# A change to a kernel

A Trainium2 kernel in raw Bass. Each change is traced through the code before it is run; then its result is given, and at the end why.

## The inputs

From the reference program:

~~~python
kernel_name = 'mk_adj_resnorm_d2_adj_r2_f76ee5'
~~~

The reference program's inputs, by name, type and shape:

~~~text
x: float32 [16, 512, 128]
adj: float32 [16, 512, 512]
nodemask: float32 [16, 512]
L0_gnn_weight: float32 [5, 128, 128]
L0_gnn_w_ih: float32 [384, 128]
L0_gnn_w_hh: float32 [384, 128]
L0_gnn_b_ih: float32 [384]
L0_gnn_b_hh: float32 [384]
L1_gnn_W1: float32 [5, 128, 256]
L1_gnn_b1: float32 [5, 256]
L1_gnn_W2: float32 [5, 256, 128]
L1_gnn_b2: float32 [5, 128]
L1_gnn_fusion_w: float32 [5]
~~~

## The kernel

This version passes the check below. Parts that the changes do not touch are left out, as marked.

~~~python
from contextlib import ExitStack
from math import e as EULER
import concourse.bass as bass
from concourse import mybir
ALU = mybir.AluOpType
ACT = mybir.ActivationFunctionType
AX_X = mybir.AxisListType.X
F32 = mybir.dt.float32
F16 = mybir.dt.float16
F8 = mybir.dt.float8e4
U32 = mybir.dt.uint32
P = 128
B, N, D = 16, 512, 128
L = 5
NI = N // P
K = B * L
GROUPS = [list(range(25)), [0, 1, 2, 3, 4, 5, 6, 7, 8], [0, 9, 10, 11, 12, 13, 14],
          [6, 7, 8, 12, 13, 14], [3, 4, 5, 9, 10, 11]]
G = len(GROUPS)
HID = 256
NH = HID // P
Q = 4
S = P // Q
NC = B // Q
EPS = 1e-5
WARM_UP = 6
WSCALE = 1024.0
UNSCALE = 1.0 / WSCALE
ROUNDS = [(0, 1, 2, 3),
          (0, 1, 2, 3, 4, 5),
          (0, 1, 2, 3, 5, 4, 6),
          (0, 1, 5, 2, 6, 3, 7, 4),
          (0, 5, 1, 6, 2, 7, 3, 8, 4),
# ... lines 34 to 42 stand in the diff
LAYER = [GRAPH[:t].count(g) for t, g in enumerate(GRAPH)]
STEP_OF = {(g, l): t for t, (g, l) in enumerate(zip(GRAPH, LAYER))}
# ... lines 45 to 51 stand in the diff
SCALED = [t + (3 if b < BY_DMA else 2) for b, t in enumerate(TURNED)]
NEW_LAYER = [LAYER.index(l) for l in range(L)]
assert len(GRAPH) == K and FIRST == sorted(FIRST) and FINAL == sorted(FINAL)
assert all(t - p >= 4 for t, p in enumerate(PREV) if p is not None)
CAST_AT = {4: 5, 5: 6, 6: 11, 7: 15, 8: 19, 9: 23, 10: 27, 11: 36, 12: 46, 13: 49, 14: 51, 15: 53}
LOAD_A_AT = {4: 3, 5: 4, 6: 8, 7: 12, 8: 16, 9: 20, 10: 24, 11: 31, 12: 39, 13: 43, 14: 47, 15: 50}
LOAD_X_AT = {4: 2, 5: 3, 6: 9, 7: 15, 8: 25, 9: 28, 10: 34, 11: 37, 12: 44, 13: 46, 14: 48, 15: 51}
assert all(k > CAST_AT.get(b - 3, 0) + 1 for b, k in LOAD_A_AT.items())
assert all(k > FIRST[b - 3] - 3 for b, k in LOAD_X_AT.items())
assert all(FIRST[b] >= k + 3 for b, k in CAST_AT.items())
TAIL = NC - 1
# ... lines 63 to 69 stand in the diff
BATCH_EA = {n: i + 1 for i, n in enumerate(("selt", "A01", "A2", "B0a", "B0b", "B1a", "B1b", "Sa", "Sb",
# ... lines 71 to 77 stand in the diff
assert BIAS_ROW < S
assert ROWS_OF == [S] + [S // 2] * (G - 1)
COL = [sum(Q * r for r in ROWS_OF[:g]) for g in range(G + 1)]
def batch_stage(k, half):
    for name, at in BATCH_AT.items():
        if at == (k, half):
            return name
    return None
def runs_of(members):
    runs = []
    for m in members:
        if runs and runs[-1][-1] == m - 1:
            runs[-1].append(m)
        else:
            runs.append([m])
    return runs
def graph_net_kernel(nc, x, adj, nodemask, weight, w_ih, w_hh, b_ih, b_hh, W1, b1, W2, b2, fusion_w, out):
    ctx = ExitStack()
    with ctx:
        def sb(name, shape, dt):
            return ctx.enter_context(nc.sbuf_tensor(name, shape, dt))
        def pb(name, shape):
            return ctx.enter_context(nc.psum_tensor(name, shape, F32))
        def sem(name):
            return ctx.enter_context(nc.semaphore(name))
        A8 = sb("A8", [P, B, NI, N], F8)
        HT = sb("HT", [P, B, 2, N], F16)
        H = sb("H", [P, B, N], F32)
        AS = sb("AS", [P, 3, NI, N], F32)
# ... lines 107 to 109 left out
        AG = sb("AG", [P, 2, 2, N], F16)
        Y = sb("Y", [P, 4, NI, D], F32)
        YM = sb("YM", [P, NI, D], F32)
        R = sb("R", [P, N], F32)
        Z = sb("Z", [P, N], F32)
        T = sb("T", [P, N], F32)
        ZH = sb("ZH", [P, N], F32)
# ... lines 117 to 120 left out
        IDF = sb("IDF", [P, P], F32)
        I32 = sb("I32", [P, S], F32)
        rows_m, rows_i, rows_h, rows_1 = 0, B * NI, B * NI + 3, B * NI + 6
        ROWS = sb("ROWS", [rows_1 + G * NH, P], F32)
        COLS = sb("COLS", [P, rows_1 + G * NH], F32)
        MASK = COLS[:, 0:rows_i].rearrange("p (b i) -> p b i", b=B)
        BI = COLS[:, rows_i:rows_h]
        BH = COLS[:, rows_h:rows_1]
        B1 = COLS[:, rows_1:].rearrange("p (g j) -> p g j", g=G)
# ... lines 130 to 138 left out
        BD = sb("BD", [P, G, NC, Q, S], F32)
        X1 = sb("X1", [P, NC, D], F32)
        CM = sb("CM", [P, G, S], F32)
        CMT = sb("CMT", [P, G, S], F32)
# ... lines 143 to 164 left out
        y_end = G * NC * S
        AM = y_flat[:, 0:y_end].rearrange("p (g c m) -> p g c m", g=G, c=NC)
        AT = y_flat[:, y_end:2 * y_end].rearrange("p (g c m) -> p g c m", g=G, c=NC)
        AB = y_flat[:, 2 * y_end:2 * y_end + NC * S].rearrange("p (c m) -> p c m", c=NC)
        AMF = y_flat[:, 0:y_end].rearrange("p (x m) -> p x m", m=S)
# ... lines 170 to 172 left out
        pR = pb("pR", [P, N])
        pZ = pb("pZ", [P, N])
        pIN = pb("pIN", [P, N])
        pHN = pb("pHN", [P, N])
        pF = pb("pF", [P, N])
        pC = pb("pC", [P, N])
        pA2 = pb("pA2", [P, 2, N])
        as_flat = AS[:, :, :, :].rearrange("p s i n -> p (s i n)")
        XE = as_flat[:, 0:D]
        RE = as_flat[:, D:2 * D]
        ZE = as_flat[:, 2 * D:3 * D]
        TE = as_flat[:, 3 * D:4 * D]
        ZHE = as_flat[:, 4 * D:5 * D]
        HE = as_flat[:, 5 * D:6 * D]
        YE = pA2[:, 0, 0:P]
        AGE = as_flat[:, 7 * D:8 * D].bitcast(F16).rearrange("p (h q n) -> p h q n", h=2, q=Q)
        HP = as_flat[:, 8 * D:9 * D].rearrange("p (q n) -> p q n", q=Q)
        ME = ONE[:, 1:2]
        def as_part(at, n):
            return as_flat[:, 9 * D + at:9 * D + at + n]
        YTB = as_part(0, TAIL * WIDE).rearrange("p (c x) -> p c x", c=TAIL)
        H1B = as_part(720, NH * TAIL * WIDE).rearrange("p (h c x) -> p h c x", h=NH, c=TAIL)
        STB = as_part(2160, TAIL * 2 * P).rearrange("p (c x) -> p c x", c=TAIL)
        S2B = as_part(2928, TAIL * 2 * D).rearrange("p (c j e) -> p c j e", c=TAIL, j=2)
        FUB = as_part(3696, TAIL * D).rearrange("p (c e) -> p c e", c=TAIL)
        BDD = as_part(4080, TAIL * P).rearrange("p (c x) -> p c x", c=TAIL)
        SELT = as_part(4464, P)
        BDA = as_part(2928, TAIL * WIDE).rearrange("p (c x) -> p c x", c=TAIL)
        SEL = as_part(720, P)
        GM = as_part(848, PACK)
        BR = as_part(976, PACK)
        RDB = as_part(0, TAIL * D)
        def packed(t, g):
            return t[:, :, SLOT[g - 1]:SLOT[g]]
        pRE, pZE = [pC[:, i * P:(i + 1) * P] for i in range(2)]
        pHNE, pINE = [pA2[:, 0, i * P:(i + 1) * P] for i in range(2)]
        LAST_BANKS = [pA2[:, 1, :], pC, pA2[:, 0, :], pC, pA2[:, 1, :], pR, pZ]
        MASKP = pF[:, N - B * NI:N].rearrange("p (b i) -> p b i", b=B)
        LAST_PARTS = [slice(0, 3), slice(3, G)]
        FUT = pF[:, 0:D]
        BACK_BANKS = [pF] * (B - 1) + [pHN]
        AGC = pC[:, 0:S]
        ld_x = [sem(f"ld_x{i}") for i in range(3)]
        ld_xr = [sem(f"ld_xr{i}") for i in range(3)]
        ld_a = [sem(f"ld_a{i}") for i in range(3)]
        ld_a0 = [sem(f"ld_a0_{i}") for i in range(NI)]
        ld_wh = sem("ld_wh")
        ld_wi = sem("ld_wi")
        ld_wl = sem("ld_wl")
        ld_r = sem("ld_r")
        ld_c = sem("ld_c")
        ld_f = sem("ld_f")
        ld_g = sem("ld_g")
        st_y = [sem(f"st_y{i}") for i in range(4)]
        st_z = sem("st_z")
        ident = sem("ident")
        consts = sem("consts")
        masks0 = sem("masks0")
        x_t = sem("x_t")
        x_hi = sem("x_hi")
        x_lo = sem("x_lo")
        wh_t = sem("wh_t")
        wh_hi = sem("wh_hi")
        wh_lo = sem("wh_lo")
        wi_t = sem("wi_t")
        wi_v = sem("wi_v")
        wl_t = sem("wl_t")
        wl_v = sem("wl_v")
        wc_mm = sem("wc_mm")
        wc_hi = sem("wc_hi")
# ... lines 243 to 251 left out
        BD_STEPS = 4 + Q
# ... lines 253 to 278 left out
        f_sum = sem("f_sum")
        f_mm = sem("f_mm")
        f_ym = sem("f_ym")
# ... lines 282 to 294 left out
        g_mm = sem("g_mm")
# ... lines 296 to 324 left out
        def _(sp):
# ... lines 326 to 347 left out
            def turn_back(b):
                sp.wait_ge(h_lo, KEPT[FINAL[b]])
# ... lines 350 to 355 left out
            def store_y(b):
                sp.wait_ge(f_on, b + 1)
                if E0 <= b < B - 2:
                    sp.wait_ge(f_dn, b - E0 + 1)
                if b >= B - 2:
                    sp.wait_ge(f_dv, b - B + 3)
                sp.dma_start(out[b, S:P, :], Y[S:P, b % 4, 0, :]).then_inc(st_y[b % 4], 16)
                sp.dma_start(out[b, P:N, :].rearrange("(i p) d -> p i d", p=P),
                             Y[:, b % 4, 1:NI, :]).then_inc(st_y[b % 4], 16)
            def store_z(c):
                sp.wait_ge(g_zo, 1)
                sp.dma_start(out[Q * c:Q * c + Q, 0:S, :], FUB[:, c, :]).then_inc(st_z, 16)
# ... lines 368 to 379 left out
            for t in range(2, K):
                transpose(t)
                for b in range(BY_DMA):
                    if t == FINAL[b] + 4:
                        turn_back(b)
                for b in range(B):
                    if t == FINAL[b] + SCALED[b] + 5:
                        store_y(b)
            for b in range(B - 4):
                if FINAL[b] + SCALED[b] + 5 >= K:
# ... lines 390 to 398 left out
        def _(pool):
# ... lines 400 to 418 left out
            def first_state(t):
                b = GRAPH[t]
                if t < 2:
                    pool.wait_ge(x_hi, t + 1)
                    pool.wait_ge(x_lo, t + 1)
                else:
                    pool.wait_ge(turn[t % 2], 16 * (t // 2))
                g_.tensor_tensor(H[:, b, :], HT[:, b, 0, :], HT[:, b, 1, :], ALU.add).then_inc(hm, 1)
            def kept_share(k):
# ... lines 428 to 434 left out
                g_.tensor_tensor(ZH[:, cs], Z[:, cs], H[:, b, cs], ALU.mult).then_inc(zh_p, 1)
            def halves(b):
# ... lines 437 to 439 left out
                g_.tensor_tensor(YM[:, :, :], y_halves(b)[:, 0], y_halves(b)[:, 1], ALU.add).then_inc(f_sum, 1)
# ... lines 441 to 444 left out
            def residual(b):
                pool.wait_ge(f_ym, b + 1)
# ... lines 447 to 449 left out
                g_.tensor_tensor(Y[:, b % 4, :, :], YM[:, :, :], XR[:, b % 3, :, :], ALU.add).then_inc(f_y, 1)
            def inverse_root(b):
# ... lines 452 to 454 left out
                if b < E0:
                    pool.wait_ge(f_mv, b + 1)
                    g_.tensor_scalar(VE[:, w, 0:NI], MV[:, w, :, 1], 1.0 + EPS, EPS * EPS, ALU.mult, ALU.add)
# ... lines 458 to 461 left out
                    g_.tensor_tensor(VE[:, w, 0:NI], MV[:, w, :, 0], RS[:, w, 0:NI], ALU.mult)
                    g_.tensor_tensor(VE[:, w, NI:NI + 1], MV[:, w, 0:1, 0], RS[:, w, NI:NI + 1], ALU.mult).then_inc(f_sc, 1)
                    pool.wait_ge(f_sc, 3 * b + 3)
                    g_.tensor_scalar(NB[:, w, :], VE[:, w, :], -1.0, None, ALU.mult).then_inc(f_nb, 1)
                    return
                pool.wait_ge(f_var, b - E0 + 1)
# ... lines 468 to 474 left out
            def prepare_batch(k):
# ... lines 476 to 484 left out
                elif k == 56:
                    for g in range(1, G):
                        n, j = len(GROUPS[g]), 0
                        dst = SEL[:, SLOT[g - 1]:SLOT[g]].rearrange("p (q j) -> p q j", q=Q)
                        src = IDF[:, :].rearrange("p (q n) -> p q n", q=Q)
                        for run in runs_of(GROUPS[g]):
                            last = g_.tensor_copy(dst[:, :, j:j + len(run)], src[:, :, run[0]:run[-1] + 1])
                            j += len(run)
                    last.then_inc(g_gp, 1)
                elif k == 58:
                    g_.tensor_copy(BDA[:, :, 0:P].rearrange("p c (q n) -> p c q n", q=Q), BD[:, 0, 0:TAIL, :, :])
                elif 59 <= k < 61:
                    for g in ((1, 2), (3, 4))[k - 59]:
                        j = 0
                        dst = BDA[:, :, P + SLOT[g - 1]:P + SLOT[g]].rearrange("p c (q j) -> p c q j", q=Q)
# ... lines 500 to 507 left out
                elif k == 57:
# ... lines 509 to 525 left out
            def early_messages(k):
                g_.tensor_copy(HP[:, GRAPH[k] - E0, :], H[:, GRAPH[k], 0:S])
                if k == K - 2:
                    g_.tensor_copy(HP[:, Q - 1, :], H[:, B - 1, 0:S])
                pool.wait_ge(ag_lo, k + 1)
                g_.tensor_copy(AGE[:, :, GRAPH[k] - E0, :], AG[:, k % 2, :, 0:S]).then_inc(e_ag, 1)
            def early_share():
                pool.wait_ge(e_z, 1)
                g_.tensor_tensor(ZHE.rearrange("p (q n) -> p q n", q=Q), ZE.rearrange("p (q n) -> p q n", q=Q),
                                 HP, ALU.mult).then_inc(e_zh, 1)
# ... lines 536 to 538 left out
            def normalise(b, blocks):
                w = b % 4
                pool.wait_ge(f_nb, b + 1)
                for i in blocks:
                    last = g_.tensor_scalar(Y[:, w, i, :], Y[:, w, i, :], MV[:, w, i, 0:1], RS[:, w, i:i + 1],
                                            ALU.subtract, ALU.mult)
# ... lines 545 to 550 left out
            def prepare(k):
# ... lines 552 to 554 left out
                elif k == 7:
# ... lines 556 to 558 left out
                elif 8 <= k < 8 + G:
                    g = k - 8
                    if g == 0:
                        pool.wait_ge(ld_c, 16 * Q)
                    last = g_.tensor_tensor(AM[:, g, :, :], AB[:, :, :],
                                            CM[:, g:g + 1, :].to_broadcast([P, NC, S]), ALU.mult)
                    if g == G - 1:
                        link(last)
                elif k == 13:
                    pool.wait_ge(cols_v, 2)
                    ins = g_.tensor_tensor(AMF, AMF, I32[:, None, :].to_broadcast([P, G * NC, S]), ALU.add)
                    ins.then_inc(am_p, 1)
                elif k == 16:
                    pool.wait_ge(deg_v, 1)
                    link(g_.tensor_tensor(DG[1], DG[0], NHALF[:, :], ALU.pow))
                    link(g_.tensor_tensor(DG[2], DG[2], DG[1], ALU.mult))
                    g_.tensor_tensor(AMF, AMF, DG[2][:, :, None].to_broadcast([P, G * NC, S]), ALU.mult)\
                        .then_inc(am_p, 1)
                elif 24 <= k < 24 + G:
                    if k == 24:
                        pool.wait_ge(ld_g, 64)
                    g = k - 24
                    g_.tensor_scalar(W2S[:, g, :, :].rearrange("p j e -> p (j e)"),
                                     W2S[:, g, :, :].rearrange("p j e -> p (j e)"),
                                     FW[:, g:g + 1], None, ALU.mult).then_inc(w2_p, 1)
                elif 19 <= k < 19 + Q:
                    rows = slice(S * (k - 19), S * (k - 19) + S)
                    if k == 19:
                        pool.wait_ge(deg_v, 2)
                    pool.wait_ge(zh_p, k + 1)
                    if LAYER[k + 2] == 0:
                        pool.wait_ge(hm, GRAPH[k + 2] + 1)
                    link(g_.tensor_tensor(BD[rows, :, :, k - 19, :].rearrange("p g c s -> p (g c) s"),
                                          AT[rows, :, :, :].rearrange("p g c m -> p (g c) m"),
                                          DG[2][rows, :, None].to_broadcast([S, G * NC, S]), ALU.mult))
# ... lines 594 to 602 stand in the diff
            first_state(2)
            for k in range(2, K):
                if k + 3 < K and LAYER[k + 3] == 0:
                    natural_lo(k + 3)
                if k == BATCH_AT["sum"][0] + 1:
                    inverse_roots_batch()
                if SPLIT[k - 1] and k >= EARLY - 2:
                    state_lo(k - 1)
                if EARLY - 2 <= k + 1 < K - 1:
                    early_messages(k + 1)
                if k == EARLY:
                    early_root()
                if k == EARLY + 1:
                    inverse_root(E0)
                    inverse_root(E0 + 1)
                for b in range(BY_DMA):
                    if k == FINAL[b] + TURNED[b]:
                        halves(b)
                if SPLIT[k - 1] and k < EARLY - 2:
                    state_lo(k - 1)
                kept_share(k)
                if k == 2:
                    first_state(3)
                if k == EARLY - 1:
                    early_share()
                if k + 2 < K and LAYER[k + 2] == 0:
                    first_state(k + 2)
                for b in range(B):
                    if k == FINAL[b] + TURNED[b] and b < B - 2:
                        residual(b)
                    if k == FINAL[b] + SCALED[b] - 1 and b < E0:
# ... lines 634 to 636 left out
            assert links[0] == BD_STEPS - 1
            residual(B - 2)
            normalise(E0, range(2))
            inverse_root(B - 2)
            normalise(E0 + 1, range(2, NI))
# ... lines 642 to 644 left out
        def _(pe):
# ... lines 646 to 657 left out
            def aggregate(k):
# ... lines 659 to 665 left out
                for i in range(NI):
                    if k == 0:
                        pe.wait_ge(a0_cast, i + 1)
                    elif LAYER[k] == 0 and i % 2 == 0:
# ... lines 670 to 678 left out
            def gates_of_state(k, between=lambda: None):
# ... lines 680 to 685 left out
                elif LAYER[k] == 0:
# ... lines 687 to 725 left out
            def early_aggregate():
                pe.wait_ge(turn[(K - 1) % 2], 16 * ((K - 1) // 2))
                pe.wait_ge(g_fu, 2)
                for i in range(NI):
                    for h in range(2):
                        last = mm(AGC, NAT[:, (K - 1) % 2, h, i, :], A8[:, B - 1, i, 0:S],
                                  start=(h == 0 and i == 0), stop=(h == 1 and i == NI - 1))
                last.then_inc(e_ac, 1)
            def early_gates():
                ht = [HT[:, E0:E0 + Q, h, 0:S] for h in range(2)]
                ag = [AGE[:, h, :, :] for h in range(2)]
                wh = [[WH[:, h, g, :] for g in range(3)] for h in range(2)]
                wc = [[WC[:, L - 1, h, g, :] for g in range(3)] for h in range(2)]
                banks = [t.rearrange("p (q n) -> p q n", q=Q) for t in (pRE, pHNE, pZE, pINE)]
                def product(bank, w, g, v, start, stop):
                    mm(bank, w[0][g], v[0], start=start, stop=False)
                    mm(bank, w[0][g], v[1], start=False, stop=False)
                    return mm(bank, w[1][g], v[0], start=False, stop=stop)
                pe.wait_ge(e_ag, Q - 1)
                pe.wait_ge(e_lo, 1)
                product(banks[1], wh, 2, ht, True, True)
                product(banks[0], wh, 0, ht, True, False)
                product(banks[0], wc, 0, ag, False, True)
                product(banks[2], wh, 1, ht, True, False)
                product(banks[2], wc, 1, ag, False, True).then_inc(e_mm, 1)
                product(banks[3], wc, 2, ag, True, True).then_inc(e_mm, 1)
            def early_back():
                pe.wait_ge(e_h, 2)
                tr(pA2[:, 0, 0:P], HE, IDF[:, :]).then_inc(e_tr, 1)
            def back(b):
                pe.wait_ge(h_v, FINAL[b] + 1)
                if b == BY_DMA:
                    pe.wait_ge(g_dv, 1)
                    pe.wait_ge(f_ym, BY_DMA)
                if b == E0:
                    pe.wait_ge(g_fu, 2)
                if b == B - 1:
                    pe.wait_ge(t_v, K)
                elif b > BY_DMA:
                    pe.wait_ge(f_ym, b)
                for i in range(NI):
                    last = tr(BACK_BANKS[b][:, i * P:(i + 1) * P], H[:, b, i * P:(i + 1) * P], IDF[:, :])
                last.then_inc(f_mm, 1)
            def conv_a(c, bank):
                pe.wait_ge(ag_lo, K)
                pe.wait_ge(e_x, 1)
                mm(bank[:, 0:COL[1]], X1[:, c, :], BD[:, 0, c, :, :], start=True, stop=True)
                mm(bank[:, COL[1]:COL[G]].rearrange("p (g q n) -> p g q n", g=G - 1, q=Q), X1[:, c, :],
                   BD[:, 1:G, c, :, 0:S // 2], start=True, stop=True).then_inc(c_mm, 1)
            def conv_b(h, bank):
                for g in range(G):
                    last = mm(bank[:, COL[g]:COL[g + 1]], W1S[:, g, h * P:(h + 1) * P], YT[:, COL[g]:COL[g + 1]],
                              start=True, stop=True)
                last.then_inc(c_mm, 1)
            def conv_s(groups, bank, behind_first=lambda: None):
                for j, g in enumerate(groups):
                    for h in range(NH):
                        last = mm(bank[:, j * P:(j + 1) * P], H1[:, h, g, :], W2S[:, g, h, :],
                                  start=(h == 0), stop=(h == NH - 1))
                    if j == 0:
                        behind_first()
                last.then_inc(c_mm, 1)
            def conv_d(c, groups, bank, biased=False):
                for j, g in enumerate(groups):
                    last = mm(bank[:, j * P:(j + 1) * P], BD[:, g, c, :, :].rearrange("p q n -> p (q n)"), S2[:, g, :],
                              start=not biased, stop=not biased or j == len(groups) - 1)
# ... lines 792 to 800 left out
            wide = [t[:, 0:TAIL * P].rearrange("p (c x) -> p c x", c=TAIL) for t in (pC, pF)]
            short = pF[:, 0:TAIL * PACK].rearrange("p (c x) -> p c x", c=TAIL)
            def batch(stage):
                if stage == "prep":
# ... lines 805 to 809 left out
                elif stage == "A01":
                    pe.wait_ge(f_x1, 2 * Q)
# ... lines 812 to 816 left out
                elif stage == "A2":
                    pe.wait_ge(f_x1, TAIL * Q)
                    pe.wait_ge(g_ea, BATCH_EA["A01"])
                    mm(pC[:, 0:WIDE], X1[:, 2, :], BDA[:, 2, :], start=True, stop=True).then_inc(g_mm, 1)
                elif stage in ("B0", "B1"):
                    h = int(stage[1])
                    pe.wait_ge(g_ea, BATCH_EA["B0a" if h else "A2"])
                    mm(wide[0], W1S[:, 0, h * P:(h + 1) * P], YTB[:, :, 0:P], start=True, stop=True).then_inc(g_mm, 1)
                    if h == 0:
                        pe.wait_ge(f_ym, E0)
# ... lines 827 to 832 left out
                elif stage == "S":
# ... lines 834 to 844 left out
                elif stage == "T":
# ... lines 846 to 850 left out
                elif stage == "D":
# ... lines 852 to 861 left out
                elif stage == "sum":
                    pe.wait_ge(g_ea, BATCH_EA["Db"])
                    mm(pF[:, 0:TAIL * D], SELT, RDB, start=True, stop=True).then_inc(g_mm, 1)
            def between(k):
# ... lines 866 to 871 left out
                if 3 <= k < L + 2:
# ... lines 873 to 877 left out
                    merge(l, pF if l % 2 else pC)
# ... lines 879 to 885 left out
            transpose_x(0, pF)
# ... lines 887 to 895 left out
            transpose_x(1, pF)
            gates_of_messages(0)
            aggregate(1)
            for k in range(1, K):
                if at := batch_stage(k, 0):
                    batch(at)
                for b in range(B):
                    if k == FINAL[b] + 2 and BY_DMA <= b < E0:
# ... lines 904 to 914 left out
                if k == EARLY - 1:
                    early_aggregate()
                    back(E0)
                if k == EARLY:
                    early_back()
                    back(E0 + 1)
                if k == EARLY + 1:
                    pe.wait_ge(c_ea, 1)
                    conv_b(0, LAST_BANKS[1])
                    gates_of_messages(k, lambda: back(E0 + 2))
# ... lines 925 to 933 left out
            pe.wait_ge(f_ym, B - 1)
# ... lines 935 to 947 left out
        def _(act):
# ... lines 949 to 954 left out
            def load_weights(k):
                if k == 3:
                    act.dma_start(FW[:, :], fusion_w.partition_broadcast(P)).then_inc(ld_f, 16)
                if 4 <= k < 4 + Q:
                    q = k - 4
                    act.dma_start(AB[S * q:S * q + S, :, :],
                                  adj.rearrange("(c q) n m -> q n c m", q=Q)[q, 0:S, :, 0:S]).then_inc(ld_c, 16)
# ... lines 962 to 969 left out
                if k == EARLY - 12:
                    act.wait_ge(a_cast, 2 * (B - 1))
                    act.dma_start(XE, x[E0:E0 + Q, 0:S, :]).then_inc(ld_e, 16)
# ... lines 973 to 982 left out
            def natural_hi(t):
                b = GRAPH[t]
                act.wait_ge(ld_x[b % 3], 16 * (b // 3 + 1))
                if t >= 2:
                    act.wait_ge(ag_mm, t - 1)
                if t >= 4 and LAYER[t - 2] == 0:
                    act.wait_ge(turn[t % 2], 16 * ((t - 2) // 2))
                fn(NAT[:, t % 2, 0, :, :], XS[:, b % 3, :, :], ACT.Copy).then_inc(nat_hi, 1)
# ... lines 991 to 1022 left out
            def masked(b):
                act.wait_ge(f_mm, b - BY_DMA + 1)
                act.wait_ge(f_y, b)
                for i in range(NI):
                    last = fn(YM[:, i, :], BACK_BANKS[b][:, i * P:(i + 1) * P], ACT.Copy, scale=MASK[:, b, i:i + 1])
                last.then_inc(f_ym, 1)
            def early_hi():
                act.wait_ge(e_ac, 1)
                fn(AGE[:, 0, Q - 1, :], AGC, ACT.Copy).then_inc(e_hi, 1)
# ... lines 1032 to 1037 left out
            def normalise(b, blocks=range(NI)):
                w = b % 4
                act.wait_ge(f_nb, b + 1)
                if b < E0:
                    n = b % Q
                    fn(X1[S * n:S * n + S, b // Q, :], Y[0:S, w, 0, :], ACT.Identity,
                       bias=NB[0:S, w, NI:NI + 1], scale=RS[0:S, w, NI:NI + 1]).then_inc(f_x1, 1)
                    blocks = list(blocks)[1:] + [0]
                for i in blocks:
                    if b < E0 and i == 0:
# ... lines 1048 to 1054 left out
            def read_b(c, h, bank):
# ... lines 1056 to 1058 left out
                for g in range(G):
                    last = fn(H1[:, h, g, :].rearrange("p (q n) -> p q n", n=S)[:, :, 0:ROWS_OF[g]],
                              bank[:, COL[g]:COL[g + 1]].rearrange("p (q n) -> p q n", q=Q), ACT.Relu,
                              bias=B1[:, g, h:h + 1])
                last.then_inc(c_ea, 1)
            wide = [t[:, 0:TAIL * P].rearrange("p (c x) -> p c x", c=TAIL) for t in (pC, pF)]
            short = pF[:, 0:TAIL * PACK].rearrange("p (c x) -> p c x", c=TAIL)
            def batch(stage):
                if stage == "prep":
                    act.wait_ge(g_mm, BATCH_MM["selt"])
                    fn(SELT, pC[:, 0:P], ACT.Copy).then_inc(g_ea, 1)
                elif stage == "A01":
                    act.wait_ge(g_mm, BATCH_MM["A01"])
                    fn(YTB[:, 0:2, :].rearrange("p c x -> p (c x)"), pC[:, 0:2 * WIDE], ACT.Copy).then_inc(g_ea, 1)
                elif stage == "A2":
                    act.wait_ge(g_mm, BATCH_MM["A2"])
                    fn(YTB[:, 2, :], pC[:, 0:WIDE], ACT.Copy).then_inc(g_ea, 1)
                elif stage in ("B0", "B1"):
# ... lines 1077 to 1079 left out
                    fn(H1B[:, h, :, 0:P], wide[0], ACT.Relu, bias=B1[:, 0, h:h + 1]).then_inc(g_ea, 1)
                    act.wait_ge(g_mm, BATCH_MM[stage + "b"])
                    for g in range(1, G):
                        last = fn(packed(H1B[:, h, :, P:WIDE], g), packed(short, g), ACT.Relu, bias=B1[:, g, h:h + 1])
                    last.then_inc(g_ea, 1)
                elif stage == "S":
# ... lines 1086 to 1088 left out
                    fn(STB[:, :, 0:P].rearrange("p c (q n) -> p c q n", q=Q)[:, :, :, 0:n],
                       wide[0].rearrange("p c (q n) -> p c q n", q=Q)[:, :, :, 0:n], ACT.Copy).then_inc(g_ea, 1)
                    act.wait_ge(g_mm, BATCH_MM["Sb"])
                    fn(STB[:, :, P:WIDE], short, ACT.Copy).then_inc(g_ea, 1)
                elif stage == "T":
                    for j, name in enumerate(("Ta", "Tb")):
                        act.wait_ge(g_mm, BATCH_MM[name])
                        fn(S2B[:, :, j, :], wide[j], ACT.Copy).then_inc(g_ea, 1)
                elif stage == "D":
                    act.wait_ge(g_mm, BATCH_MM["Db"])
                    fn(RDB, pF[:, 0:TAIL * D], ACT.Relu).then_inc(g_ea, 1)
            act.dma_start(XS[:, 0, :, :], x[0, :, :].rearrange("(i p) d -> p i d", p=P)).then_inc(ld_x[0], 16)
            for row, src in ((rows_i, b_ih.rearrange("(g p) -> g p", p=P)),
                             (rows_h, b_hh.rearrange("(g p) -> g p", p=P)),
                             (rows_m, nodemask.rearrange("b (i p) -> (b i) p", p=P)),
                             (rows_1, b1.rearrange("g (j p) -> (g j) p", p=P))):
                act.dma_start(ROWS[row:row + src.shape[0], :], src).then_inc(ld_r, 16)
            act.wait_ge(consts, 1)
            fn(FS[:, 3:4], ONE[:, 0:1], ACT.Sigmoid)
            natural_hi(0)
            transposed_hi(0, pF)
            act.wait_ge(wh_t, 1)
            fn(WH[:, 0, :, :].rearrange("p g d -> p (g d)"), pA2[:, 1, 0:3 * D], ACT.Copy,
               scale=WSCALE).then_inc(wh_hi, 1)
            act.wait_ge(wi_t, 1)
            fn(WT, pIN[:, :], ACT.Copy).then_inc(wi_v, 1)
            merged_hi(0, pIN)
            natural_hi(1)
            aggregated_hi(0)
            transposed_hi(1, pF)
            act.wait_ge(cols_v, 1)
# ... lines 1120 to 1128 stand in the diff
                if k + 3 < K and LAYER[k + 3] == 0:
                    natural_hi(k + 3)
                load_weights(k)
                for b in range(B):
                    if b >= 4 and k == LOAD_A_AT[b]:
                        load_a(b)
                    if b >= 4 and k == LOAD_X_AT[b]:
                        load_x(b)
                    if k == FINAL[b]:
                        load_xr(b)
# ... lines 1139 to 1145 stand in the diff
                if 3 <= k < L + 2:
                    merged_hi(k - 2, pF if (k - 2) % 2 else pC)
                if at := batch_stage(k, 1):
                    batch(at)
                if k == EARLY - 1:
                    early_hi()
                if k == EARLY + 1:
                    read_a(TAIL, LAST_BANKS[0])
                reset_gate(k)
                update_gate(k)
                if k == 1:
                    natural_hi(3)
                if EARLY - 1 <= k <= EARLY:
                    masked(E0 + k - EARLY + 1)
                if k == EARLY + 1:
                    read_b(TAIL, 0, LAST_BANKS[1])
                new_gate(k)
                if k <= 2:
                    aggregated_hi(k + 1)
                if k == EARLY - 1:
                    early_gate(RE, pRE, BRZ[:, 0:1], e_r)
                    early_gate(ZE, pZE, BRZ[:, 1:2], e_z)
                    early_new()
            read_b(TAIL, 1, LAST_BANKS[2])
            normalise(E0, range(2, NI))
            normalise(E0 + 1, range(2))
            for part, groups in enumerate(LAST_PARTS):
                act.wait_ge(c_mm, 4 + part)
                n = (groups.stop - groups.start) * D
# ... lines 1175 to 1184 left out
            act.dma_start(out[E0:B, 0:S, :], ZO[:, :]).then_inc(st_z, 16)
        @block.vector
        def _(dve):
# ... lines 1188 to 1196 left out
            def split_lo(dst_hi, dst_lo, bank):
                return v.scalar_tensor_tensor(out=dst_lo, in0=bank[:, 0:3 * D].rearrange("p (g d) -> p g d", g=3),
                                              scalar=WSCALE, in1=dst_hi, op0=ALU.mult, op1=ALU.subtract)
# ... lines 1200 to 1215 left out
            def candidate(k):
                cs = COLS_OF[k]
                dve.wait_ge(sig_r, k + 1)
                v.scalar_tensor_tensor(out=T[:, cs], in0=pHN[:, cs], scalar=BHN[:, 0:1], in1=R[:, cs],
                                       op0=ALU.add, op1=ALU.mult).then_inc(t_v, 1)
# ... lines 1221 to 1223 left out
            def new_state(k):
                cs = COLS_OF[k]
                dve.wait_ge(n_a, k + 1)
                v.scalar_tensor_tensor(out=pIN[:, cs], in0=Z[:, cs], scalar=1.0, in1=pIN[:, cs],
                                       op0=ALU.subtract, op1=ALU.mult).then_inc(e_v, 1)
# ... lines 1229 to 1231 left out
            def early_lo():
                dve.wait_ge(e_hi, 1)
                v.tensor_tensor(AGE[:, 1, Q - 1, :], AGC, AGE[:, 0, Q - 1, :], ALU.subtract).then_inc(e_lo, 1)
            def early_candidate():
                dve.wait_ge(e_r, 1)
                dve.wait_ge(e_mm, 2)
                v.scalar_tensor_tensor(out=TE, in0=pHNE, scalar=BHN[:, 0:1], in1=RE,
                                       op0=ALU.add, op1=ALU.mult).then_inc(e_t, 1)
                dve.wait_ge(e_t, 1)
                v.tensor_tensor(TE, pINE, TE, ALU.add).then_inc(e_t, 1)
            def early_state():
                dve.wait_ge(e_n, 1)
                v.scalar_tensor_tensor(out=pINE, in0=ZE, scalar=1.0, in1=pINE,
                                       op0=ALU.subtract, op1=ALU.mult).then_inc(e_h, 1)
                dve.wait_ge(e_h, 1)
                dve.wait_ge(e_zh, 1)
                v.tensor_tensor(HE, ZHE, pINE, ALU.subtract).then_inc(e_h, 1)
            def early_stats():
                dve.wait_ge(e_tr, 1)
                dve.wait_ge(ld_e, 16)
                v.scalar_tensor_tensor(out=YE, in0=pA2[:, 0, 0:P], scalar=ME, in1=XE,
                                       op0=ALU.mult, op1=ALU.add).then_inc(e_y, 1)
                dve.wait_ge(e_y, 1)
                v.bn_stats(ZST[:, :], YE).then_inc(e_var, 1)
                dve.wait_ge(e_var, 1)
                v.bn_aggr(MV[:, 4 + TAIL, 1, :], ZST[:, :]).then_inc(e_var, 1)
                dve.wait_ge(e_var, 2)
                v.tensor_scalar(VE[:, 4 + TAIL, 1:2], MV[:, 4 + TAIL, 1:2, 1], EPS, None, ALU.add).then_inc(e_var, 1)
            def early_x():
                dve.wait_ge(e_rs, 1)
                v.tensor_scalar(X1[:, TAIL, :], YE, MV[:, 4 + TAIL, 1, 0:1], RS[:, 4 + TAIL, 1:2],
                                ALU.subtract, ALU.mult).then_inc(e_x, 1)
            def masked(b):
                if b < BY_DMA:
                    dve.wait_ge(f_sum, b + 1)
                    src, mask = YM[:, :, :], MASKP
                else:
                    mask = MASK
                    dve.wait_ge(f_mm, b - BY_DMA + 1)
                    dve.wait_ge(f_y, b)
                    src = BACK_BANKS[b][:, :].rearrange("p (i d) -> p i d", i=NI)
                v.tensor_tensor(YM[:, :, :], src, mask[:, b, :].unsqueeze(2).to_broadcast([P, NI, D]), ALU.mult).then_inc(f_ym, 1)
            def stats_of_rows(b):
                dve.wait_ge(f_y, b + 1)
                for i in range(NI):
                    last = v.bn_stats(ST[:, i, :], Y[:, b % 4, i, :])
                last.then_inc(f_st, 1)
            def variances(b):
                w = b % 4
                dve.wait_ge(f_st, b + 1)
                if b >= 4:
                    dve.wait_ge(f_nb, b - 3)
                for i in range(NI):
                    last = v.bn_aggr(MV[:, w, i, :], ST[:, i, :])
                last.then_inc(f_mv, 1)
                if b < E0:
                    return
                dve.wait_ge(f_mv, b + 1)
                v.tensor_scalar(VE[:, w, 0:NI], MV[:, w, :, 1], 1.0 + EPS, EPS * EPS, ALU.mult, ALU.add)
                v.tensor_scalar(VE[:, w, NI:NI + 1], MV[:, w, 0:1, 1], EPS, None, ALU.add).then_inc(f_var, 1)
            def stats(b):
                if b > 0:
                    dve.wait_ge(f_mv, b)
                stats_of_rows(b)
                variances(b)
            def scales(b):
                w = b % 4
                dve.wait_ge(f_rs, b - E0 + 1)
                v.scalar_tensor_tensor(out=NB[:, w, 0:NI], in0=MV[:, w, :, 0], scalar=-1.0, in1=RS[:, w, 0:NI],
                                       op0=ALU.mult, op1=ALU.mult).then_inc(f_nb, 1)
            def normalise(b, blocks):
                w = b % 4
                for i in blocks:
                    last = v.tensor_scalar(Y[:, w, i, :], Y[:, w, i, :], MV[:, w, i, 0:1], RS[:, w, i:i + 1],
                                           ALU.subtract, ALU.mult)
                last.then_inc(f_dv, 1)
            def masked_residual(b):
                dve.wait_ge(f_mm, b - BY_DMA + 1)
                dve.wait_ge(st_y[b % 4], 32 * (b // 4))
                dve.wait_ge(ld_xr[b % 3], 16 * (b // 3 + 1))
                for i in range(NI):
                    last = v.scalar_tensor_tensor(out=Y[:, b % 4, i, :], in0=BACK_BANKS[b][:, i * P:(i + 1) * P],
                                                  scalar=MASK[:, b, i:i + 1], in1=XR[:, b % 3, i, :],
                                                  op0=ALU.mult, op1=ALU.add)
# ... lines 1316 to 1320 left out
            def softmax_scale():
# ... lines 1322 to 1324 left out
                link(v.tensor_scalar(FW[:, :], FW[:, :], FS[:, 0:1], None, ALU.mult))
            def sum_degrees():
# ... lines 1327 to 1330 left out
                link(v.tensor_scalar(DG[1], DG[2], -1.0, 1.0, ALU.mult, ALU.add))
                link(v.transpose(CMT[:, :, :].bitcast(U32).rearrange("p g s -> p (g s)"),
                                 CM[:, :, :].bitcast(U32).rearrange("p g s -> p (g s)")))
                v.tensor_tensor(DG[2].rearrange("p (g c) -> p g c", g=G), DG[1].rearrange("p (g c) -> p g c", g=G),
                                CMT[:, :, 0:1].to_broadcast([P, G, NC]), ALU.mult).then_inc(deg_v, 1)
            def transpose_adjacency():
                dve.wait_ge(am_p, 2)
                v.transpose(AT.rearrange("p g c m -> p (g c m)").bitcast(U32),
                            AM.rearrange("p g c m -> p (g c m)").bitcast(U32)).then_inc(deg_v, 1)
                link(v.tensor_tensor(MS[:, :], FW[:, :], CMT[:, :, 0], ALU.mult))
            def scale_biases():
                dve.wait_ge(ld_g, 64)
                for g in range(G):
                    last = v.tensor_scalar(B2S[:, g, :], B2S[:, g, :], MS[:, g:g + 1], None, ALU.mult)
                last.then_inc(b2_v, 1)
                dve.wait_ge(b2_v, 1)
            def prepare(k):
                if k == 2:
                    dve.wait_ge(wl_t, 1)
                    v.tensor_copy(WLT[:, 1:L, :].rearrange("p l d -> p (l d)"), pC[:, :]).then_inc(wl_v, 1)
                if 3 <= k < L + 2:
                    merged_lo(k - 2, pF if (k - 2) % 2 else pC)
                if k == 3:
                    for q in range(Q):
                        v.tensor_copy(ONE[S * q:S * q + S, 1:2], MASK[0:S, E0 + q, 0:1])
                    for q in range(Q):
                        last = v.tensor_copy(I32[S * q:S * q + S, :], IDF[S * q:S * q + S, S * q:S * q + S])
                    last.then_inc(cols_v, 1)
                elif k == 5:
                    softmax_shift()
                elif k == 8:
                    softmax_scale()
                elif k == 9:
                    v.tensor_copy(MASKP, MASK)
                elif k == 14:
                    sum_degrees()
                elif k == 17:
                    transpose_adjacency()
                elif k == 18:
                    scale_biases()
            wide = [t[:, 0:TAIL * P].rearrange("p (c x) -> p c x", c=TAIL) for t in (pC, pF)]
            def batch_matrices():
                dve.wait_ge(g_mm, BATCH_MM["bdd"])
                dve.wait_ge(g_gp, BATCH_GP["br"])
                blocks = BDD[:, :, 0:PACK]
                v.tensor_tensor(blocks, pF[:, 0:TAIL * PACK].rearrange("p (c x) -> p c x", c=TAIL),
                                GM[:, None, :].to_broadcast([P, TAIL, PACK]), ALU.mult)
                v.tensor_scalar(STB[:, :, BIAS_ROW], pC[:, P:P + 1].to_broadcast([P, TAIL]), FW[:, 0:1], None, ALU.mult)
                link(v.tensor_tensor(STB[:, :, WIDE:WIDE + G - 1],
                                     pC[:, None, P + 1:P + G].to_broadcast([P, TAIL, G - 1]),
                                     FW[:, None, 1:G].to_broadcast([P, TAIL, G - 1]), ALU.mult))
                v.tensor_tensor(blocks, blocks, BR[:, None, :].to_broadcast([P, TAIL, PACK]), ALU.add).then_inc(g_dv, 1)
            def batch_first():
                dve.wait_ge(g_mm, BATCH_MM["Da"])
                v.scalar_tensor_tensor(out=FUB[:, :, :], in0=wide[0], scalar=0.0, in1=X1[:, 0:TAIL, :],
                                       op0=ALU.max, op1=ALU.add).then_inc(g_fu, 1)
            def batch_sum():
                dve.wait_ge(g_mm, BATCH_MM["sum"])
                dve.wait_ge(g_fu, 1)
                v.tensor_tensor(FUB[:, :, :], wide[1], FUB[:, :, :], ALU.add).then_inc(g_fu, 1)
                dve.wait_ge(g_fu, 2)
                for c in range(TAIL):
                    last = v.bn_stats(ZSTB[:, c, :], FUB[:, c, :])
                last.then_inc(g_z, 1)
                dve.wait_ge(g_z, 1)
                for c in range(TAIL):
# ... lines 1397 to 1400 left out
            def batch_normalise():
                dve.wait_ge(g_rs, 1)
                for c in range(TAIL):
                    last = v.tensor_scalar(FUB[:, c, :], FUB[:, c, :], MV[:, 4 + c, 0, 0:1], RS[:, 4 + c, 0:1],
                                           ALU.subtract, ALU.mult)
# ... lines 1406 to 1413 left out
            def normalise_z():
                dve.wait_ge(z_p, 1)
                v.tensor_scalar(ZO[:, :], FUT, MV[:, 4 + TAIL, 0, 0:1], RS[:, 4 + TAIL, 0:1],
                                ALU.subtract, ALU.mult).then_inc(z_o, 1)
            transposed_lo(0, pF)
# ... lines 1419 to 1428 left out
            v.tensor_scalar(BHN[:, :], BH[:, 2:3], WSCALE, None, ALU.mult).then_inc(cols_v, 1)
            aggregated_lo(0)
            transposed_lo(1, pF)
# ... lines 1432 to 1435 left out
            for k in range(1, K):
# ... lines 1437 to 1448 left out
                if k == EARLY:
                    early_stats()
                    dve.wait_ge(f_mv, E0)
                    stats_of_rows(E0)
                    early_x()
                if k == EARLY + 1:
                    stats(E0 + 1)
                for b in range(B):
                    if b >= 4 and k == CAST_AT[b] + 1:
                        cast_half(b, 1)
                    if k == FINAL[b] + TURNED[b] + 2 and b < BY_DMA:
# ... lines 1460 to 1468 left out
                if k == BATCH_AT["prep"][0]:
                    batch_matrices()
                if k == BATCH_AT["D"][0]:
                    batch_first()
                if k == BATCH_AT["sum"][0]:
                    batch_sum()
                if k == BATCH_AT["sum"][0] + 1:
                    batch_normalise()
                for b in range(B):
                    if k == FINAL[b] + TURNED[b] and b < E0:
                        masked(b)
                    if k == FINAL[b] + TURNED[b] + 1 and b < E0:
                        if b < BY_DMA:
# ... lines 1482 to 1486 left out
                if k == EARLY:
                    variances(E0)
# ... lines 1489 to 1504 left out
def kernel(**inputs):
# ... lines 1506 to 1514 left out
    args.append(nc.dram_tensor("out_dram", (B, N, D), F32, kind="ExternalOutput").ap())
# ... lines 1516 to 1518 left out
~~~

## The check

Each version is built for the chip and then run in the instruction-level simulator with its race detector on. The run must end, and the outputs must be finite and agree with the reference within bounds. A version can fail by a data race, a semaphore race, a deadlock, NaN or inf, wrong values, a read of memory that it has not written, or a refusal by the build. The simulator fills memory that was never written with NaN and refuses most reads of bytes that still belong to an earlier tile. The race detector takes semaphore waits and drains, with what follows from them, as order. Queue order serves between TensorE's matmuls and transposes, except in the row-tile case below; on another engine it does not order a compute instruction's write after an earlier compute instruction's read, whatever the distance. It also counts as data races, when nothing orders them, two engines on one PSUM bank and 32-partition quadrant, reads included; two matmuls from different row tiles of one tiling mode into one bank and quadrant; and two Pool instructions in which different Q7 cores both read or both write the same 16 partitions, the cores being counted from each operand's start partition. A wait on an engine's compute instruction covers its earlier compute instructions. Most reads of SBUF or PSUM bytes last written under another tensor's name are refused, padding included.

## Change 1, to the kernel above

~~~diff
--- before.py
+++ after.py
@@ -34,9 +34,11 @@
           (6, 7, 9, 4, 5, 8),
           (6, 10, 7, 8, 9),
           (11, 10, 7, 8, 9),
-          (11, 10, 12, 8, 9, 13, 14, 15),
-          (11, 10, 12, 9, 11, 13, 14, 15),
-          (10, 11, 12, 13, 14, 15),
+          (11, 10, 12, 8, 9),
+          (11, 10, 13, 9),
+          (11, 10, 14, 15),
+          (11, 12, 13, 14, 15),
+          (12, 13, 14, 15),
           (12, 13, 14, 15),
           (12, 13, 14, 15)]
 GRAPH = [g for turn in ROUNDS for g in turn]
@@ -45,7 +47,7 @@
 FIRST = [STEP_OF[b, 0] for b in range(B)]
 FINAL = [STEP_OF[b, L - 1] for b in range(B)]
 PREV = [STEP_OF[g, l - 1] if l else None for g, l in zip(GRAPH, LAYER)]
-BY_DMA = 10
+BY_DMA = E0 = 12
 SPLIT = [l < L - 1 or g < BY_DMA for g, l in zip(GRAPH, LAYER)]
 KEPT = [sum(SPLIT[:t + 1]) for t in range(K)]
 TURNED = [3 if b < BY_DMA else 1 for b in range(B)]
@@ -63,7 +65,7 @@
 SLOT = [Q * sum(len(m) for m in GROUPS[1:g]) for g in range(1, G + 1)]
 PACK = SLOT[-1]
 WIDE = P + PACK
-BATCH_AT = {"prep": (62, 0), "A01": (64, 0), "A2": (70, 1), "B0": (72, 0), "B1": (72, 1), "S": (73, 0),
+BATCH_AT = {"prep": (62, 0), "A01": (64, 0), "A2": (71, 1), "B0": (72, 0), "B1": (72, 1), "S": (73, 0),
             "T": (73, 1), "D": (74, 0), "sum": (75, 0)}
 BATCH_MM = {n: i + 1 for i, n in enumerate(("selt", "bdd", "A01", "A2", "B0a", "B0b", "B1a", "B1b", "Sa", "Sb",
                                             "Ta", "Tb", "Da", "Db", "sum"))}
@@ -71,7 +73,7 @@
                                             "Ta", "Tb", "Db"))}
 BATCH_GP = {n: i + 1 for i, n in enumerate(("zero", "sel", "ge", "le", "br", "bda", "row"))}
 EARLY = K - 2
-E0 = Q * TAIL
+assert E0 == Q * TAIL
 COLS_OF = [slice(S if t >= K - Q else 0, N) for t in range(K)]
 ROWS_OF = [S if max(m) >= S // 2 else S // 2 for m in GROUPS]
 BIAS_ROW = len(GROUPS[0])
@@ -594,9 +596,9 @@
             natural_lo(0)
             first_state(0)
             natural_lo(1)
-            first_state(1)
             kept_share(0)
             natural_lo(2)
+            first_state(1)
             state_lo(0)
             kept_share(1)
             natural_lo(3)
@@ -1120,9 +1122,9 @@
             reset_gate(0)
             update_gate(0)
             load_a(3)
+            natural_hi(2)
             new_gate(0)
             aggregated_hi(1)
-            natural_hi(2)
             for k in range(1, K):
                 if 2 < k < K - 1:
                     aggregated_hi(k + 1)
@@ -1139,7 +1141,7 @@
                 if at := batch_stage(k, 0):
                     batch(at)
                 for b in range(B):
-                    if k == FINAL[b] + SCALED[b] and b < E0:
+                    if k == FINAL[b] + SCALED[b] + 1 and b < E0:
                         normalise(b)
                 if SPLIT[k - 1]:
                     state_hi(k - 1)
~~~

### Trace

1. The hunks in order.
- ROUNDS: the tail rounds are rewritten; GRAPH, LAYER, FIRST, FINAL and PREV change.
- `BY_DMA = E0 = 12` (was 10 and 12): touches SPLIT, KEPT, TURNED, SCALED, `turn_back`, `halves`, `masked`, `back`, and the semaphores f_mm, f_ym, f_sum, g_dv.
- BATCH_AT "A2" moves from (70, 1) to (71, 1): pC, f_x1.
- E0 becomes an assert.
- Pool prologue: `first_state(1)` moves behind `natural_lo(2)`: hm, H[:, 1].
- ScalarE prologue: `natural_hi(2)` moves before `new_gate(0)`: NAT slot 0.
- ScalarE `normalise(b)` runs one step later: f_x1, f_on, Y, X1, NB, RS.

2. Step numbers. The old tail has 8+8+6+4+4 = 30 entries. The new tail has 5+4+4+5+4+4+4 = 30. K = 80, so the tail starts at step 50.
New tail:
- 50-54: 11,10,12,8,9
- 55-58: 11,10,13,9
- 59-62: 11,10,14,15
- 63-67: 11,12,13,14,15
- 68-71, 72-75, 76-79: 12,13,14,15

The round before the tail (45-49) is 11,10,7,8,9, and the one before that (40-44) is 6,10,7,8,9. Graph 11 runs at 45, 50, 55, 59, 63, so FINAL[11] = 63. Graph 10 runs at 41, 46, 51, 56, 60, so FINAL[10] = 60. FINAL[9] = 58, FINAL[8] = 53, FINAL[7] = 47. FINAL[12..15] = 76..79 and FIRST[11..15] = 45, 52, 57, 61, 62.
Old tail: FINAL[8] = 61, FINAL[9] = 61 or so needs a recount. Old 50-57: 11,10,12,8,9,13,14,15. Old 58-65: 11,10,12,9,11,13,14,15. Old 66-71: 10,11,12,13,14,15. So the old values were FINAL[8] = 53, FINAL[9] = 61, FINAL[10] = 66, FINAL[11] = 67, and FIRST[13..15] = 55, 56, 57.

3. The asserts.
- FIRST and FINAL are sorted.
- Gaps of at least 4: graph 11 has 5, 5, 4, 4; graph 10 has 56→60; graph 9 has 54→58; graph 15 has 62→67; graph 14 has 61→66.
- `FIRST[b] >= k + 3`: 52≥49, 57≥52, 61≥54, 62≥56.
- `k > FIRST[b - 3] - 3` for LOAD_X: b = 15 gives 51 > 49, b = 14 gives 48 > 42. FIRST up to 12 is unchanged.
- E0 = 4·3 = 12.

All hold, so the build gets past the header.

4. `back(b)` with BY_DMA = E0 = 12. The condition `BY_DMA <= b < E0` is now empty. The first call is `back(12)` at k = EARLY−1 = 77. It waits for g_dv ≥ 1, f_ym ≥ 12 and g_fu ≥ 2, and writes pF.
- f_ym is incremented by VectorE `masked(b)` for b < 12, the last at k = 63+3 = 66, so it reaches 12.
- The f_mm waits are `b - BY_DMA + 1`: 1 for b = 12 and 4 for b = 15, matching four `back` calls.
- ScalarE `masked(12)` waits `f_y >= 12`. Pool `residual(11)` at k = 66 supplies that value.

The counts fit.

5. MASKP in pF. For b < BY_DMA, VectorE `masked` reads `mask = MASKP`, which is `pF[:, N - B * NI:N]`, columns 448..511, written at `prepare(9)`. The old last reader was b = 9 at k = 61+3 = 64. The new readers are b = 9 at 61, b = 10 at 63 and b = 11 at 66.
Is MASKP overwritten first? The "bdd" stage writes `pF[:, 0:TAIL * PACK]`. PACK = 4·(9+7+6+6) = 112, so that is 336 columns, below 448. The data survives until `back(12)`, which sits behind f_ym ≥ 12. The values are intact.

6. The same bank, in time. pF is one 2 KiB bank. The Trainium skill ("PSUM — Partial Sum Buffer") states that two engines on one bank and quadrant collide even at disjoint columns, reads included. The pF accesses near the new reads:
- The TensorE "prep" matmul at k = 62, half 0.
- VectorE `batch_matrices` at k = 62, which waits `g_mm >= BATCH_MM["bdd"]`.
- VectorE `masked(10)` at k = 63 and `masked(11)` at k = 66. These come after that wait in the VectorE queue, so they are ordered after the bdd write.
- `masked(9)` is now at k = 61, before that wait. In the old order it was at 64, behind it.

Is the read of `masked(9)` ordered before the prep matmul? VectorE order in trip 61 is `candidate(61)`, then `masked(9)` late in the trip. TensorE runs `batch(at)` at the top of trip k = 62, after its trip-61 work.

7. What TensorE has seen at that point. Trip 61 work, the gates of step 61 and the aggregate of 62, can wait only on VectorE results of step 60 or earlier, or on the split of messages for 61. The gates of step 61 precede `candidate(61)` through `sig_r`.
`masked(9)` itself waits `f_sum >= 10`. That comes from Pool `halves(9)` at k = 61, before `kept_share(61)`. No printed TensorE wait before prep names f_ym ≥ 10, nor any VectorE increment issued after `masked(9)`. The printed f_ym waits on TensorE are in `back`, at B0 (`pe.wait_ge(f_ym, E0)`, k = 72) and at the end.
The body of "prep" (lines 805-809) is left out, so a wait there cannot be read. The old schedule had its last earlier MASKP reader at b = 8, k = 56, six steps before prep, where ordinary step waits cover it. The new distance is one trip. An indirect chain through `g_gp` from Pool would need a Pool increment after `residual(9)`, which waits f_ym ≥ 10 at k = 61. The printed preparations run at k = 56..60, earlier than that. On the printed lines the pair is left unordered.

8. A2 and the later `normalise`. SCALED for b < 12 is 6. ScalarE `normalise(11)` runs at 63+7 = 70, and A2 at (71, 1) waits f_x1 ≥ 12, which is met.
A01 at (64, 0) waits f_x1 ≥ 8, from `normalise(7)` at 47+7 = 54. `store_y(b)` at FINAL+11 waits f_on, which arrives at FINAL+7.
Slot w = b % 4 is reused by graph b+4. For 7→11 and 8→12 the finals are 16 and 23 steps apart. The B0 write to pF waits f_ym ≥ 12, which covers `masked(11)`. Nothing blocks here.

9. The prologue moves.
- `natural_hi(2)` waits `ag_mm >= 1` and `ld_x[2] >= 16`. `aggregate(0)` precedes `aggregated_hi(0)`, which is already issued, so the NAT slot 0 overwrite is covered and there is no cycle with `new_gate(0)`.
- `first_state(1)` still precedes `first_state(2)`, so hm counts in graph order.
- `kept_share(0)` reads H[:, 0] from `first_state(0)`, and `kept_share(1)` still follows `first_state(1)`. The same-engine waits there are in lines 428-434, which are left out.

10. Weighing. The asserts, semaphore counts and values hold, and no deadlock was found. The riskiest access is VectorE `masked(9)` reading MASKP in pF at k = 61 against the TensorE bdd write into pF at k = 62. No printed line closes it, but the prep waits and the placement of VectorE's aggregate split are left out, and either could close it. The forecast is a PSUM bank race, with a pass as the close second.

Verdict before the run: it fails with a data race (chance of passing: 42 in 100).

### Result

The version failed with a data race.

~~~text
PsumBankConflict: PSUM bank conflict (core 0): DVE READ(pF) and the earlier PE WRITE(pF) both use PSUM bank 4, partitions 0-31, and nothing orders them: the earlier instruction is PE instruction #1654 and engine DVE is only synchronized with PE instructions through #1651.
Prior Instruction I-3392 :  PE Matmult out=[dt.float32@pF_set:[[512, 128], [1, 336]]] in=[dt.float32@AS_set+4208:[[6144, 128], [240, 3], [1, 112]], dt.float32@AS_set+1872:[[6144, 128], [1, 128]]] start_tensor_calc=True stop_tensor_calc=True tile_size=(128, 128) tile_position=(0, 0)  update:S[g_mm]++1
Current Instruction I-6575 : DVE TensorTensor wait:S[f_sum]>=10 out=[dt.float32@YM_set:[[512, 128], [1, 512]]] in=[dt.float32@YM_set:[[512, 128], [1, 512]], dt.float32@pF_set+484:[[512, 128], [1, 4], [0, 128]]] op=AluOpType.mult  update:S[f_ym]++1
~~~

## Trying a fix

Steps 6 and 7 found this fault: the instruction with `S[f_sum]>=10` is VectorE `masked(9)`, and PE #1654, 336 columns wide, is the bdd product of "prep". TensorE must wait for the tenth f_ym first, keeping the schedule.

~~~diff
--- before.py
+++ after.py
@@ -900,4 +900,6 @@
             aggregate(1)
             for k in range(1, K):
+                if k == BATCH_AT["prep"][0]:
+                    pe.wait_ge(f_ym, sum(FINAL[b] + TURNED[b] < k for b in range(BY_DMA)))
                 if at := batch_stage(k, 0):
                     batch(at)
~~~

At k = 62 the sum is 10, so the bdd write follows the mask read of graph 9. Graphs 10 and 11 read behind the wait in `batch_matrices`, and B0 waits for twelve. `masked(9)` needs `halves(9)` of trip 61, which likely needs nothing from TensorE's trip 62, so a cycle is unlikely. The main risk is a second race hidden by the first, in YM, the turned halves or the moved prologue lines. Chance of passing: 77 in 100.

The patched version passed the check.

The run confirms that the wait for ten f_ym closes the conflict and that the check finds no second fault behind it; the patched version was not run on a chip. The forecast's "likely needs nothing from TensorE's trip 62" rested on left-out lines; the pass shows no deadlock. The patch cures the fault. It gives up the overlap of "prep" with `masked(9)` and keeps the whole change. No run tested its other hunks alone.

## Why change 1 failed

The rule that decides the case goes by bank and quadrant, not by address: the Trainium skill ("PSUM — Partial Sum Buffer") states that two engines collide there even at disjoint columns, reads included. By that page, an overlap on a chip raises `PSUM_COLLISION`, and the reader mostly gets wrong data.

Before the change, `masked(9)` ran at k = 64, behind the wait of `batch_matrices` for the bdd product.

The trace in hindsight. Steps 6 and 7 decided it, and they hold on the pair. One value in step 2 is false: it first gives old "FINAL[8] = 61"; it is 53, as the same step corrects. Step 7 rested on the left-out body of "prep" and on a guess about what TensorE waits for in trip 61; step 9 rested on the left-out waits of `kept_share`. The result settles the doubt of step 10: no left-out line orders the pair. The trace named no second fault, and the patched version keeps the moves checked in steps 8 and 9.

To carry over. When a new schedule shifts the step at which an engine reads a small table parked in a PSUM bank, recompute that step for every such read and place it against each access of another engine to the same bank and quadrant, disjoint columns included. A read that was ordered only by standing behind another stage's wait loses that order once it moves ahead of it.
